# A change to a kernel

A Trainium2 kernel in raw Bass. Each change is traced through the code before it is run; then its result is given, and at the end why.

## The inputs

From the reference program:

~~~python
kernel_name = 'mk_gnn_preln_d4_gnn_r32_5c0426'
~~~

The reference program's inputs, by name, type and shape:

~~~text
x: float32 [3125, 128]
src: int32 [100000]
dst: int32 [100000]
L0_gnn_W: float32 [128, 128]
L0_gnn_b: float32 [128]
L1_gnn_Ws: float32 [3, 128, 128]
L1_gnn_Wd: float32 [3, 128, 128]
L1_gnn_att_s: float32 [3, 4, 32]
L1_gnn_att_d: float32 [3, 4, 32]
L1_gnn_b: float32 [3, 128]
L2_gnn_M_w: float32 [128, 256]
L2_gnn_M_b: float32 [128]
L2_gnn_U_w: float32 [128, 1664]
L2_gnn_U_b: float32 [128]
L2_gnn_bn_gamma: float32 [128]
L2_gnn_bn_beta: float32 [128]
L3_gnn_W1_neigh: float32 [128, 128]
L3_gnn_W1_root: float32 [128, 128]
L3_gnn_b1: float32 [128]
L3_gnn_W2_neigh: float32 [128, 128]
L3_gnn_W2_root: float32 [128, 128]
L3_gnn_b2: float32 [128]
~~~

## The kernel

This version passes the check below. Parts that the changes do not touch are left out, as marked.

~~~python
from contextlib import ExitStack
import concourse.bass as bass
from concourse import mybir
ALU = mybir.AluOpType
ACT = mybir.ActivationFunctionType
F32 = mybir.dt.float32
BF16 = mybir.dt.bfloat16
F16 = mybir.dt.float16
I32 = mybir.dt.int32
P = 128
D = 128
H = 4
C = D // H
HC = C + 1
GATW = H * HC
BIG = 1.5e38
NEG_SLOPE, GAT_EPS = 0.2, 1e-16
LN_EPS, BN_EPS, STD_EPS, PNA_DELTA = 1e-5, 1e-5, 1e-30, 2.5
GAT, PNA = "gat", "pna"
KINDS = [GAT, GAT, GAT, PNA]
SLOTS = 4
BT = 5
GAT_SMALL = 19
ROWS_SLOTS = 2
G, W = 512, 16
GJ = G // P
HOTS = 4
CONVS = 4
STATES = 6
DENSE_T = 32
class Pass:
    def __init__(self, number, kind, lane, before):
        self.number, self.kind = number, kind
        self.steps = 7 if kind == PNA else 14
        self.by_pe = {GAT: 1, PNA: 0}[kind]
# ... lines 36 to 39 left out
        self.table_w = H * HC + 2 * H if kind == GAT else D
        self.step_w = self.table_w
        self.state_w = {PNA: 4 * D, GAT: GATW + H}[kind]
# ... lines 43 to 52 left out
        self.splits0 = b.splits0 + (5 if b.by_pe else 0) if b else 0
        self.small0 = b.small0 + (GAT_SMALL * b.groups if b.kind == GAT else 0) if b else 0
        self.exps0 = b.exps0 + (b.groups if b.kind == GAT else 0) if b else 0
    def gathered(self, rnd):
        return self.gathers0 + self.by_dma * 16 + rnd * (self.by_dma * 16)
    def updated(self, rnd, s):
        n = self.group_updates
        return rnd * (SLOTS * n) + (self.steps0 + (s + 1) * n)
def build(nc, x, src, dst, W0, b0, Ws, Wd, att_s, att_d, gat_b, M_w, M_b, U_w, U_b, gamma, beta,
          W1n, W1r, b1, W2n, W2r, b2, out):
    N, E = x.shape[0], src.shape[0]
    NT = 25
    NN = P * NT
    NB = NT // BT
    TAIL = N - (NT - 1) * P
    MID = N // 2
    LANE = 784
    EP = P * LANE
    LAST_LANE = E - (P - 1) * LANE
# ... lines 72 to 74 left out
    CP = nC // 2
    nS = nC + nT - 1
    STEPS = -(-nS // STATES) * STATES
    QW = NT * W
    DUMP = nT + 4
    LAST_PAIR = E - (CP - 1) * 2 * G
    LATE = 96
# ... lines 82 to 84 left out
    NBK = len(blocks)
    TPB = DENSE_T * W // P
    def tiles(b):
        return range(TPB * b, min(TPB * b + TPB, NT))
    passes = []
    for n, kind in enumerate(KINDS):
        passes.append(Pass(n, kind, LANE, passes[-1] if passes else None))
    TW = max(p.table_w for p in passes)
    GMAX = max(NT * (2 * TW + D), max(SLOTS * p.steps * p.step_w for p in passes))
    RMAX = max(ROWS_SLOTS * p.steps * p.state_w for p in passes)
    with ExitStack() as ctx:
        def sb(name, shape, dt=F32):
            return ctx.enter_context(nc.sbuf_tensor(name, shape, dt))
        def ps(name, shape):
            return ctx.enter_context(nc.psum_tensor(name, shape, F32))
        def sem(name):
            return ctx.enter_context(nc.semaphore(name))
        table_d = {w: nc.dram_tensor(f"table{w}", (NN, w), F32).ap() for w in {p.table_w for p in passes}}
        rows_d = {w: nc.dram_tensor(f"rows{w}", (EP, w), F32).ap() for w in {p.state_w for p in passes}}
        start_ad_d = nc.dram_tensor("start_ad", (EP + NN, H), F32).ap()
        pe_src_d = nc.dram_tensor("pe_src_d", (LANE // 14 * P,), F16).ap()
        edge_d = nc.dram_tensor("edge_d", (nC, 3 * G), F16).ap()
        A_d = nc.dram_tensor("A_d", (DUMP + STEPS, P, QW), F32).ap()
        SIDE = GMAX + RMAX
        SIDE_W = max(LANE * H, NT * (GATW + H))
        TAB = SIDE + SIDE_W
        TAB_W = NT * 3 * TW // 2
        ROOT = TAB + TAB_W
        ABUF = DENSE_T * QW
        U = 2 * ABUF
        MB = U + NT * D
        BIGW = max(ROOT + NT * D, MB + 2 * DENSE_T * W)
        big = sb("big", [P, BIGW])
        xt = sb("xt", [P, NT, D])
        hT = sb("hT", [P, NT, P])
# ... lines 120 to 127 left out
        ident = sb("ident", [P, P])
        ident_h = sb("ident_h", [P, P], F16)
        ones = sb("ones", [P, P])
        before = sb("before", [P, P])
# ... lines 132 to 157 left out
        rowb = sb("rowb", [P, 10, D])
        B0, BG, BM, BU, BGAM, BBET, B1, B2 = 0, 1, 4, 5, 6, 7, 8, 9
# ... lines 160 to 170 left out
        Z = sb("Z", [P, 4 * D])
        sm = sb("sm", [P, 3, NT, 2 * H])
# ... lines 173 to 176 left out
        psT = [ps(f"psT{i}", [P, 512]) for i in range(2)]
        psY = [ps(f"psY{i}", [P, 512]) for i in range(2)]
# ... lines 179 to 185 left out
        ring = big[:, 0:SIDE]
        side = big[:, SIDE:SIDE + SIDE_W]
        table_s = big[:, TAB:TAB + TAB_W].bitcast(BF16).rearrange("p (t c w) -> p t c w", c=3, w=TW)
        root = big[:, ROOT:ROOT + NT * D].rearrange("p (t d) -> p t d", d=D)
# ... lines 190 to 194 left out
        def words(at, n):
            return big[:, at:at + n]
# ... lines 197 to 228 left out
        PS = LANE // 14
# ... lines 230 to 234 left out
        def gathered_rows(p, s):
            n = p.steps * p.step_w
            return ring[:, s * n:(s + 1) * n].rearrange("p (k w) -> p k w", w=p.step_w)
        def state_rows(p, r):
            n = p.steps * p.state_w
            return ring[:, GMAX + r * n:GMAX + (r + 1) * n].rearrange("p (k w) -> p k w", w=p.state_w)
        def ytab(p):
            return ring[:, 0:NT * p.table_w].rearrange("p (t w) -> p t w", w=p.table_w)
        aggT = ring[:, NT * 4 * D:NT * 4 * D + 8 * P].rearrange("p (a w) -> p a w", a=2)
        mean_sq = ring[:, NT * 4 * D + 8 * P:NT * 4 * D + 8 * P + BT * D].rearrange("p (t d) -> p t d", d=D)
        rest = ring[:, NT * (TW + D):NT * (2 * TW + D)].rearrange("p (t w) -> p t w", w=TW)
        assert NT * (2 * TW + D) <= GMAX and NT * 4 * D + 8 * P + BT * D <= SIDE and NT * 4 * D <= ABUF
        spans = [keep_all[:, 1, 1:LANE + 1], dst_i[:].bitcast(BF16)[:, 0:LANE],
                 dst_i[:].bitcast(BF16)[:, LANE:2 * LANE], span8[:]]
        def ends(p):
            return ring[:, 0:NT * p.state_w].rearrange("p (t w) -> p t w", w=p.state_w)
        def pick_t(t):
            return pick[:, P * t:P * t + P]
        ad_lane = side[:, 0:LANE * H].rearrange("p (j h) -> p j h", h=H)
        crossed = side[:, 0:NT * (GATW + H)].rearrange("p (t w) -> p t w", w=GATW + H)
        hbn = side[:, 0:NT * D].rearrange("p (t w) -> p t w", w=D)
        cleared, side_cleared = sem("cleared"), sem("side_cleared")
# ... lines 257 to 264 left out
        dve_chain = sem("dve_chain")
# ... lines 266 to 280 left out
        u_rdy = sem("u_rdy")
        hT_ps, hT_rdy = sem("hT_ps"), sem("hT_rdy")
        y_ps, y_rdy = sem("y_ps"), sem("y_rdy")
        table_out = sem("table_out")
# ... lines 285 to 295 left out
        hi_rdy, rest_rdy, mid_rdy, split_rdy = sem("hi_rdy"), sem("rest_rdy"), sem("mid_rdy"), sem("split_rdy")
# ... lines 297 to 311 left out
        node_ps, node_rdy = sem("node_ps"), sem("node_rdy")
        ends_in = [sem(f"ends_in{b}") for b in range(NB)]
        ga_in, ga_rdy = sem("ga_in"), sem("ga_rdy")
# ... lines 315 to 333 left out
        def dense_weights(m):
            if m == 0:
                return wT[:, 0, :], wT[:, 0, :]
            return w_sage[:, m - 1, 0:D], w_sage[:, m - 1, D:2 * D]
# ... lines 338 to 340 left out
            def by_tiles(dram, t0, t1):
                return dram[t0 * P:t1 * P, :].rearrange("(t p) w -> p t w", p=P)
# ... lines 343 to 377 left out
            def load_counts(m, b):
                a, n = blocks[b]
                at = NBK * m + b
                z = (at + 1) % 2
                if at >= 2:
                    sp.wait_ge(dense_ps, at - 1)
                if m == 0 and b >= 2:
                    sp.wait_ge(red_rdy, b - 1)
                sp.dma_start(abuf[z][:, 0:n, :], A_d[a:a + n, :, :].rearrange("b p q -> p b q")).then_inc(a_in[z], 16)
# ... lines 387 to 401 left out
                def broadcast(rnd, s):
                    sp.dma_start(src_bc[:, s % 2, :], pe_src_d[bass.ds(
                        rnd * (SLOTS * P) + s * P, P)].partition_broadcast(P)).then_inc(src_bc_in[s % 2], 16)
# ... lines 405 to 409 left out
                def store(rnd, final=False):
                    for s in range(SLOTS):
                        if p.by_pe and not (final and s >= SLOTS - 2):
                            sp.wait_ge(is_src_rdy, rnd * (p.hots * SLOTS) + (p.hots0 + p.hots * (s + 1)))
                            broadcast(rnd, s + 2)
                        sp.wait_ge(updated, p.updated(rnd, s))
                        sp.dma_start(lanes[:, bass.ds(rnd * (SLOTS * p.steps) + s * p.steps, p.steps), :],
                                     state_rows(p, s % ROWS_SLOTS)).then_inc(rows_out[s % ROWS_SLOTS], 16)
# ... lines 418 to 439 left out
        def _(pool):
# ... lines 441 to 468 left out
            for p in passes:
                g = p.number
                if p.kind == GAT:
# ... lines 472 to 476 left out
                    for t in range(NT):
                        pool.wait_ge(y_rdy, 2 * NT * p.number + 2 * (t + 1))
                        pool.indirect_dma_start(out=start_ad_d, out_offset=bass.IndirectOffsetOnAxis(
                            ap=start_i[:, t:t + 1], axis=0), in_=ytab(p)[:, t, GATW + H:GATW + 2 * H],
# ... lines 481 to 488 left out
                if p.by_pe:
                    pool.wait_ge(split_rdy, p.splits0 + 5)
                def gather(rnd):
                    for s in range(SLOTS):
# ... lines 493 to 516 left out
        def _(act):
            def deviations(n):
                for b in range(NB):
                    at = slice(BT * b, BT * (b + 1))
                    act.wait_ge(var_rdy, NB * n + b + 1)
                    nc.scalar.activation(rstd[:, at], mv[:, at, 1], ACT.Sqrt, bias=eps[:, 0:1]).then_inc(std_rdy, 1)
            def normalize(n):
                for b in range(NB):
                    act.wait_ge(norm_rdy, NB * n + b + 1)
                    for t in range(BT * b, BT * (b + 1)):
                        ins = nc.scalar.activation(u[:, t, :], xt[:, t, :], ACT.Relu, bias=shift[:, t:t + 1],
                                                   scale=rstd[:, t:t + 1])
                    ins.then_inc(u_rdy, 1)
            def keep_hT(stage):
                for b in range(7):
                    k = min(4, NT - 4 * b)
                    act.wait_ge(hT_ps, 7 * stage + b + 1)
                    nc.scalar.activation(hT[:, 4 * b:4 * b + k, :],
                                         psT[b % 2][:, 0:k * P].rearrange("f (t n) -> f t n", n=P),
                                         ACT.Relu).then_inc(hT_rdy, 1)
            def sums_out(m, b):
                at = NBK * m + b
                n = blocks[b][1] * W
                act.wait_ge(dense_ps, at + 1)
                if at >= 2:
                    act.wait_ge(node_out_ps, NT * ((at - 2) // NBK) + tiles((at - 2) % NBK)[-1] + 1)
                nc.scalar.copy(mb[at % 2][:, 0:n], psT[at % 2][:, 0:n]).then_inc(mb_rdy, 1)
            for to, frm in loads:
                act.dma_start(to, frm).then_inc(w_in, 16)
            act.wait_ge(part_rdy, 1)
            nc.scalar.copy(edge_s[:, :, 0, :], part_i[0].rearrange("p (a e) -> p a e", a=2)).then_inc(edge_rdy, 1)
            act.wait_ge(part_rdy, 2)
            nc.scalar.copy(edge_s[:, :, 2, :], part_i[3].rearrange("p (a e) -> p a e", a=2)).then_inc(edge_rdy, 1)
            deviations(0)
            normalize(0)
# ... lines 552 to 574 left out
            nc.scalar.activation(amp[:], deg[:], ACT.Ln, bias=1.0).then_inc(ln_rdy, 1)
            deviations(1)
            act.wait_ge(dense_ps, NBK)
            normalize(1)
            for p in passes:
                g = p.number
                keep_hT(p.number + 1)
                for b in range(6 if p.by_pe else 0):
                    w = p.table_w
                    if b < 5:
                        act.wait_ge(y_rdy, 2 * NT * p.number + 10 * (b + 1))
                        nc.scalar.copy(table_s[:, 5 * b:5 * b + 5, 0, 0:w], ytab(p)[:, 5 * b:5 * b + 5, :]).then_inc(hi_rdy, 1)
                    if b >= 1:
                        act.wait_ge(rest_rdy, p.splits0 + b)
                        nc.scalar.copy(table_s[:, 5 * b - 5:5 * b, 1, 0:w], rest[:, 5 * b - 5:5 * b, 0:w]).then_inc(mid_rdy, 1)
                def window(rnd, s):
                    at = bass.ds(rnd * (SLOTS * p.steps) + s * p.steps, p.steps)
                    z = s % SLOTS
                    nc.scalar.copy(src_win[:, z, 0:p.steps], src_i[:, at]).then_inc(src_rdy, 1)
                    nc.scalar.copy(keep_win[:, z, :, 0:p.steps], keep[:, :, at]).then_inc(keep_rdy, 1)
                def one_hots_read(rnd, s, final=False):
                    if p.by_pe and not (final and s == SLOTS):
                        act.wait_ge(fetched, rnd * SLOTS + (p.pe_groups0 + s + 1))
# ... lines 598 to 611 left out
                def group(rnd, s, final):
# ... lines 613 to 617 left out
                    if p.kind == GAT:
                        act.wait_ge(small, rnd * (GAT_SMALL * SLOTS) + (p.small0 + GAT_SMALL * s + 16))
                        nc.scalar.activation(cw_p, d_b[:], ACT.Exp).then_inc(exp_rdy, 1)
                        one_hots_read(rnd, s + 1, final)
                        if not (final and s >= SLOTS - 2):
# ... lines 623 to 640 left out
                if p.by_pe:
                    act.wait_ge(split_rdy, p.splits0 + 5)
                    act.wait_ge(table_out, 16 * NB * (p.number + 1))
                    one_hots(0, 0)
# ... lines 645 to 652 left out
                        group(rnd, s, False)
                for s in range(SLOTS):
                    group(p.rounds - 1, s, True)
                if p.kind == GAT:
                    act.wait_ge(laneE_in, g + 1)
                    nc.scalar.activation(lane_e[:], lane_e[:], ACT.Exp).then_inc(laneE_rdy, 1)
                    for b in range(NB):
                        at = slice(BT * b, BT * (b + 1))
                        act.wait_ge(ga_in, NB * g + b + 1)
                        nc.scalar.activation(sm[:, 1, at, :], sm[:, 1, at, :], ACT.Exp).then_inc(ga_rdy, 1)
                    if g == 2:
                        deviations(2)
                        normalize(2)
                else:
                    for t in range(NT):
                        if t % BT == 0:
# ... lines 669 to 673 left out
                        if t >= 2:
                            act.wait_ge(pna_ps, t - 1)
                        nc.scalar.copy(aggT[:, t % 2, :], psT[t % 2][:]).then_inc(aggT_rdy, 1)
                    for b in range(NB):
                        at = slice(BT * b, BT * (b + 1))
                        act.wait_ge(bn_dev, b + 1)
                        nc.scalar.activation(root[:, at, :], hbn[:, at, :], ACT.Square).then_inc(bn_sq_in, 1)
                    act.wait_ge(bn_var, 1)
                    nc.scalar.activation(bn[:, 2, :], bn[:, 1, :], ACT.Sqrt, bias=eps[:, 0:1]).then_inc(bn_std, 1)
# ... lines 683 to 692 left out
                    nc.scalar.copy(hT[:, TPB * v:TPB * v + k, :],
                                   [psL, psZ][v % 2][:, 0:k * P].rearrange("f (t n) -> f t n", n=P)).then_inc(h1T_rdy, 1)
            for b in range(NBK):
                sums_out(2, b)
        @block.tensor
        def _(pe):
            def to_features(stage):
                for b in range(7):
                    if b >= 2:
                        pe.wait_ge(hT_rdy, 7 * stage + b - 1)
                    pe.wait_ge(u_rdy, NB * stage + min(4 * b + 3, NT - 1) // BT + 1)
                    for t in range(4 * b, min(4 * b + 4, NT)):
                        ins = nc.tensor.transpose(psT[b % 2][:, (t % 4) * P:(t % 4 + 1) * P], u[:, t, :], ident[:])
                    ins.then_inc(hT_ps, 1)
            def neighbour_sums(m, b, rows):
                at = NBK * m + b
                n = blocks[b][1]
                pe.wait_ge(a_in[(at + 1) % 2], 16 * (at // 2 + 1))
                if at >= 2:
                    pe.wait_ge(mb_rdy, at - 1)
                for s in range(NT):
                    ins = nc.tensor.matmul(psT[at % 2][:, 0:n * W].rearrange("f (b w) -> f b w", w=W), rows[:, s, :],
                                           abuf[(at + 1) % 2][:, 0:n, W * s:W * s + W], start=(s == 0), stop=(s == NT - 1))
                ins.then_inc(dense_ps, 1)
            def node_outputs(m, b):
                at = NBK * m + b
                neigh, own = dense_weights(m)
                pe.wait_ge(mb_rdy, at + 1)
                for t in tiles(b):
                    i = NT * m + t
                    if i >= 2:
                        pe.wait_ge(node_out, i - 1)
                    k = t - TPB * b
                    nc.tensor.matmul(psY[i % 2][:, 0:D], mb[at % 2][:, k * P:(k + 1) * P], neigh, start=True, stop=True)
                    nc.tensor.matmul(psY[i % 2][:, D:2 * D], hT[:, t, :], own, start=True, stop=True).then_inc(node_out_ps, 1)
            pe.wait_ge(const_rdy, 9)
            pe.wait_ge(marks_rdy, 1)
# ... lines 730 to 771 left out
            pe.wait_ge(dl_rdy, 1)
            nc.tensor.transpose(psH[:, 0:P], dlast[:, 0, :], ident[:]).then_inc(dl_ps, 1)
            pe.wait_ge(pe_cols, 1)
            nc.tensor.transpose(psS[0:PS, 0:P], lane_x[:, 0, 0:PS], ident[:]).then_inc(pe_src_ps, 1)
            pe.wait_ge(pe_src_rdy, 1)
            pe.wait_ge(hT_rdy, 7)
            for b in range(NBK + 1):
                if b < NBK:
# ... lines 780 to 793 left out
            nc.tensor.matmul(psS[:, 64:64 + NT], before[:], deg[:], start=True, stop=True)
            nc.tensor.matmul(psS[:, 96:96 + NT], ones[:], deg[:], start=True, stop=True).then_inc(total_ps, 1)
            pe.wait_ge(pick_rdy, NBK)
            for t in range(NT):
                ins = nc.tensor.matmul(psH[:, t:t + 1], pick_t(t), ones[:, 0:1], start=True, stop=True)
            ins.then_inc(cross_ps, 1)
            pe.wait_ge(node_out, NT)
            for p in passes:
                g = p.number
                to_features(p.number + 1)
                w = w_att[:, g, :] if p.kind == GAT else wT[:, 1:3, :].rearrange("p a d -> p (a d)")
                for t in range(NT):
                    pe.wait_ge(hT_rdy, 7 * (p.number + 1) + t // 4 + 1)
                    if t >= 2:
                        pe.wait_ge(y_rdy, 2 * NT * p.number + 2 * (t - 1))
                    nc.tensor.matmul(psY[t % 2][:, 0:w.shape[1]], hT[:, t, :], w, start=True, stop=True).then_inc(y_ps, 1)
                def fetch(rnd):
                    for s in range(SLOTS):
                        if type(rnd) is not int or rnd > 0 or s > 1:
                            pe.wait_ge(fetched_rdy, rnd * SLOTS + (p.pe_groups0 + s - 1))
                        for t in range(NT):
                            pe.wait_ge(is_src_rdy, rnd * (p.hots * SLOTS) + (p.hots0 + p.hots * s + t * p.hots // NT + 1))
                            ins = nc.tensor.matmul(psY[s % 2][:, 0:3 * p.table_w], is_src[:, t, 0:P],
                                                   table_s[:, t, :, :].rearrange("p c w -> p (c w)"),
                                                   start=(t == 0), stop=(t == NT - 1))
                        ins.then_inc(fetched, 1)
                pe.wait_ge(y_rdy, 2 * NT * (p.number + 1))
                if p.kind == PNA:
                    for t in range(NT):
                        if t >= 2:
                            pe.wait_ge(own_rdy, t - 1)
                        nc.tensor.matmul(psY[t % 2][:, 0:D], hT[:, t, :], wT[:, 3, :], start=True, stop=True).then_inc(own_ps, 1)
                    pe.wait_ge(own_rdy, NT)
                if p.by_pe:
                    pe.wait_ge(split_rdy, p.splits0 + 5)
                    fetch(0)
                    with pe.Fori(1, p.rounds, 1) as rnd:
# ... lines 831 to 845 left out
                for t in range(NT):
                    if t >= 2:
                        pe.wait_ge(node_rdy, NT * p.number + t - 1)
                    nc.tensor.matmul(psY[t % 2][:, 0:p.state_w], pick_t(t), Z[:, 0:p.state_w],
                                     start=True, stop=True).then_inc(node_ps, 1)
                if p.kind == PNA:
                    pe.wait_ge(node_rdy, NT * (p.number + 1))
                    def node_sum(t):
                        n = P if t < NT - 1 else TAIL
                        pe.wait_ge(pna_rdy, t + 1)
                        return nc.tensor.matmul(psS[:, 0:D], ones[0:n, :], hbn[0:n, t, :], start=(t == 0), stop=(t == NT - 1))
# ... lines 857 to 887 left out
            def back_to_features(b):
                bank = [psL, psZ][b % 2]
                if b >= 2:
                    pe.wait_ge(h1T_rdy, b - 1)
                pe.wait_ge(h1_rdy, tiles(b)[-1] + 1)
                for t in tiles(b):
                    k = t - TPB * b
                    ins = nc.tensor.transpose(bank[:, k * P:(k + 1) * P], h1[:, t, :], ident[:])
                ins.then_inc(h1T_ps, 1)
# ... lines 897 to 910 left out
        def _(dve):
            v = nc.vector
            chain = [0]
            def link(ins):
                chain[0] += 1
                ins.then_inc(dve_chain, 1)
                dve.wait_ge(dve_chain, chain[0])
            def over_heads(a, n):
                return a.unsqueeze(len(a.shape)).broadcast_to(list(a.shape) + [n])
            def over_feats(a):
                return a.unsqueeze(2).broadcast_to([P, a.shape[1], D])
            def over_tiles(a, n):
                return a.unsqueeze(1).broadcast_to([P, n, D])
            def moments(b):
                for t in range(BT * b, BT * (b + 1)):
                    ins = v.bn_stats(stats[:, t, :], xt[:, t, :])
                link(ins)
                for t in range(BT * b, BT * (b + 1)):
                    ins = v.bn_aggr(mv[:, t, :], stats[:, t, :])
                ins.then_inc(var_rdy, 1)
            def scales(norm):
                for b in range(NB):
                    at = slice(BT * b, BT * (b + 1))
                    dve.wait_ge(std_rdy, NB * norm + b + 1)
                    link(v.reciprocal(rstd[:, at], rstd[:, at]))
                    v.scalar_tensor_tensor(shift[:, at], mv[:, at, 0], -1.0, rstd[:, at],
                                           ALU.mult, ALU.mult).then_inc(norm_rdy, 1)
# ... lines 938 to 946 left out
            def fields():
                dve.wait_ge(dst_g_in, 48)
                v.tensor_single_scalar(part_i[0], dst_g, 4, op=ALU.arith_shift_right).then_inc(part_rdy, 1)
                v.tensor_single_scalar(part_i[1], dst_g, W - 1, op=ALU.bitwise_and).then_inc(field_rdy, 1)
                dve.wait_ge(src_g_in, 48)
                v.tensor_single_scalar(part_i[3], src_g, P - 1, op=ALU.bitwise_and).then_inc(part_rdy, 1)
                v.tensor_single_scalar(part_i[2], src_g, 7, op=ALU.arith_shift_right).then_inc(field_rdy, 1)
                dve.wait_ge(field_rdy, 1)
                v.tensor_scalar(dlow, part_i[1], 1.0, None, ALU.add).then_inc(field_rdy, 1)
                dve.wait_ge(field_rdy, 3)
                v.scalar_tensor_tensor(edge_s[:, :, 1, :], part_i[2].rearrange("p (a e) -> p a e", a=2), float(W),
                                       dlow.rearrange("p (a e) -> p a e", a=2), ALU.mult, ALU.add).then_inc(edge_rdy, 1)
# ... lines 959 to 983 left out
            def columns():
                dve.wait_ge(edge_t_in, 64)
                for k in range(4):
                    v.scalar_tensor_tensor(q_t[:, k, :], edge_t[:, k, 0, :], T_c[:, k:k + 1], edge_t[:, k, 1, :],
                                           ALU.is_equal, ALU.mult).then_inc(q_rdy, 1)
                for k in range(4):
                    dve.wait_ge(qT_ps, k + 1)
                    v.tensor_copy(qT[:, :, k * P:(k + 1) * P],
                                  psT[0][:].rearrange("p (j t) -> p j t", j=GJ)).then_inc(qT_rdy, 1)
            def counts():
                link(v.memset(state_a[:, STATES - 1, :], 0.0))
                def hots(t):
                    if t >= HOTS:
                        dve.wait_ge(conv_ps, t - HOTS + 1)
                    v.tensor_tensor(hot_l[:, t % HOTS, :, :].rearrange("p j (l c) -> p j l c", c=2),
                                    iota_l.rearrange("p (l c) -> p l c", c=2).unsqueeze(1).broadcast_to([P, GJ, P // 2, 2]),
                                    loT[:, :, t, :].unsqueeze(2).broadcast_to([P, GJ, P // 2, 2]), ALU.is_equal)
                    for j in range(GJ - 1):
                        ins = v.tensor_scalar(hot_q[:, t % HOTS, j, :], iota_q, qT[:, j, t:t + 1], None, ALU.is_equal)
                    ins.then_inc(hot_v, 1)
# ... lines 1004 to 1017 left out
            def weights():
                for b in range(4):
                    dve.wait_ge(wT_ps, b + 1)
                    v.tensor_copy(wT[:, 4 * b:4 * b + 4, :],
                                  psT[b % 2][:].rearrange("p (k d) -> p k d", d=D)).then_inc(wT_rdy, 1)
                dve.wait_ge(w_in, 16 * len(loads))
                link(v.tensor_tensor(att_sb[:, 0, :, :], att_sb[:, 0, :, :], w_att[:, :, 0:D], ALU.mult))
                link(v.tensor_tensor(att_sb[:, 1, :, :], att_sb[:, 1, :, :], w_d, ALU.mult))
                for k in range(2):
                    for n in range(3):
                        link(v.reduce_sum(w_att[:, n, D + H * k:D + H * (k + 1)],
                                          att_sb[:, k, n, :].rearrange("p (h c) -> p h c", h=H), mybir.AxisListType.X))
# ... lines 1030 to 1070 left out
            def degrees(b):
                n = blocks[b][1]
                dve.wait_ge(a_in[(b + 1) % 2], 16 * (b // 2 + 1))
                if b >= 2:
                    dve.wait_ge(deg_ps, b - 1)
                v.reduce_sum(reds[b % 2][:, 0:n * W].rearrange("p (b w) -> p b w", w=W),
                             abuf[(b + 1) % 2][:, 0:n, :].rearrange("p b (s w) -> p b w s", w=W),
                             mybir.AxisListType.X).then_inc(red_rdy, 1)
# ... lines 1079 to 1125 left out
                    while normed < NB and BT * normed + BT - 1 <= tiles(b - 1)[-1]:
                        dve.wait_ge(node_out, BT * (normed + 1))
                        moments(normed)
                        normed += 1
            dve.wait_ge(pick_rdy, NBK)
            v.tensor_copy(tmp[:, 0, :], deg[:]).then_inc(deg_rdy, 1)
            scales(1)
            dve.wait_ge(total_ps, 1)
            link(v.tensor_tensor_scan(tmp[:, 0, :], ones[:, 0:NT], psS[:, 96:96 + NT], 0.0, ALU.mult, ALU.add))
            link(v.tensor_tensor(tmp[:, 0, :], tmp[:, 0, :], psS[:, 96:96 + NT], ALU.subtract))
            link(v.tensor_tensor(start[:], tmp[:, 0, :], psS[:, 64:64 + NT], ALU.add))
            link(v.tensor_tensor(last[:], start[:], deg[:], ALU.add))
            link(v.tensor_scalar(tmp[:, 1, :], last[:], -1.0, 0.0, ALU.add, ALU.max))
# ... lines 1139 to 1149 left out
            link(v.tensor_scalar(amp[:], amp[:], 1.0 / PNA_DELTA, None, ALU.mult))
            dve.wait_ge(cross_ps, 1)
            link(v.tensor_scalar(cbias[:], psH[:, 0:NT], -1.0, BIG, ALU.add, ALU.mult))
            for p in passes:
                g = p.number
                y = ytab(p)
                if p.kind == GAT:
                    link(v.memset(y[:, :, C:GATW:HC], 1.0))
                w = p.table_w
                def split(b):
                    if p.by_pe and 1 <= b <= 5:
                        at = slice(5 * b - 5, 5 * b)
                        dve.wait_ge(hi_rdy, p.splits0 + b)
                        dve.wait_ge(y_rdy, 2 * NT * p.number + 10 * b)
                        v.tensor_tensor(rest[:, at, 0:w], y[:, at, :], table_s[:, at, 0, 0:w], ALU.subtract).then_inc(rest_rdy, 1)
                    if p.by_pe and b >= 2:
                        at = slice(5 * b - 10, 5 * b - 5)
                        dve.wait_ge(mid_rdy, p.splits0 + b - 1)
                        v.tensor_tensor(table_s[:, at, 2, 0:w], rest[:, at, 0:w], table_s[:, at, 1, 0:w],
                                        ALU.subtract).then_inc(split_rdy, 1)
                if p.kind == PNA:
                    dve.wait_ge(hT_ps, 7 * (p.number + 2))
                for t in range(NT):
                    dve.wait_ge(y_ps, NT * p.number + t + 1)
                    pt = psY[t % 2]
                    if p.kind == GAT:
                        v.tensor_copy(y[:, t, 0:GATW].rearrange("p (h c) -> p h c", h=H)[:, :, 0:C],
                                      pt[:, 0:D].rearrange("p (h c) -> p h c", h=H)).then_inc(y_rdy, 1)
                        v.tensor_copy(y[:, t, GATW:GATW + 2 * H], pt[:, D:D + 2 * H]).then_inc(y_rdy, 1)
                    else:
                        v.tensor_copy(y[:, t, :], pt[:, 0:D]).then_inc(y_rdy, 1)
                        v.tensor_tensor(root[:, t, :], pt[:, D:2 * D], rowb[:, BM, :], ALU.add).then_inc(y_rdy, 1)
                    if t % 5 == 4:
                        split(t // 5)
                split(5)
                split(6)
                if p.kind == GAT:
                    dve.wait_ge(ad_in, 16 * (g + 1))
                    link(v.tensor_tensor(ad_lane, ad_lane, over_heads(fresh[:], H), ALU.mult))
                    dve.wait_ge(ad_first_in, 16 * (g + 1))
                    link(v.tensor_copy(ad_lane[:, 0, :], ad_first[:, GATW + H:GATW + 2 * H]))
                    for h in range(H):
# ... lines 1192 to 1196 left out
                if p.kind == PNA:
                    dve.wait_ge(y_rdy, 2 * NT * (p.number + 1))
                    link(v.tensor_tensor(root[:], root[:], over_feats(has[:]), ALU.mult))
                    link(v.tensor_tensor(xt[:], xt[:], over_tiles(rowb[:, BBET, :], NT), ALU.add))
                    for t in range(NT):
                        dve.wait_ge(own_ps, t + 1)
                        v.tensor_tensor(hbn[:, t, :], psY[t % 2][:, 0:D], rowb[:, BU, :], ALU.add).then_inc(own_rdy, 1)
                    dve.wait_ge(own_rdy, NT)
                if p.number:
# ... lines 1206 to 1209 left out
                def group(rnd, s, final=False):
# ... lines 1211 to 1224 left out
                    if p.kind == GAT:
                        s0 = p.small0 + GAT_SMALL * s
                        sat = rnd * (GAT_SMALL * SLOTS)
                        def after(n):
                            dve.wait_ge(small, sat + (s0 + n))
                        edges = bass.ds(rnd * (SLOTS * p.steps) + s * p.steps, p.steps)
                        e = e_b[:, 0:p.steps, :]
                        v.tensor_tensor(e, rows[:, :, GATW:GATW + H], ad_lane[:, edges, :], ALU.add).then_inc(small, 1)
                        after(1)
                        v.scalar_tensor_tensor(e, e, NEG_SLOPE, e, ALU.mult, ALU.max).then_inc(small, 1)
                        frm = e_b
                        for i in range(4):
# ... lines 1237 to 1240 left out
                            v.tensor_tensor(far_b[:, 0:n, :], frm[:, far:far + n, :], over_heads(linked, H),
                                            ALU.min).then_inc(small, 1)
                            after(3 + 2 * i)
                            v.tensor_tensor(top_b[:, 0:n, :], frm[:, 0:n, :], far_b[:, 0:n, :], ALU.max).then_inc(small, 1)
# ... lines 1245 to 1255 left out
                    if p.kind == GAT:
# ... lines 1257 to 1264 left out
                        v.tensor_tensor(state[:, 0, 0:GATW].rearrange("p (h c) -> p h c", h=H),
                                        prev[0][:, 0:GATW].rearrange("p (h c) -> p h c", h=H),
                                        over_heads(cw_p[:, 0, :], HC), ALU.mult).then_inc(updated, 1)
                        dve.wait_ge(updated, at + (n0 + 1))
                        v.tensor_tensor(state[:, 0, 0:GATW], state[:, 0, 0:GATW], rows[:, 0, 0:GATW],
                                        ALU.add).then_inc(updated, 1)
                        for k in range(1, p.steps):
                            dve.wait_ge(updated, at + (n0 + k + 1))
                            v.scalar_tensor_tensor(state[:, k, 0:GATW], prev[k][:, 0:GATW], kw[:, 0, k:k + 1],
                                                   rows[:, k, 0:GATW], ALU.mult, ALU.add).then_inc(updated, 1)
                    else:
                        for k in range(p.steps):
# ... lines 1277 to 1281 left out
                            v.scalar_tensor_tensor(state[:, k, 2 * D:4 * D], prev[k][:, 2 * D:4 * D], kw[:, 1, k:k + 1],
                                                   psR[k][:, D:3 * D], ALU.min, ALU.max).then_inc(updated, 1)
                for s in range(SLOTS):
                    group(0, s)
# ... lines 1286 to 1291 left out
                if p.kind == GAT:
# ... lines 1293 to 1313 left out
                    link(v.tensor_copy(z[:, :, C:HC], heads[1][:, :, 0:1]))
                    v.tensor_copy(Z[:, GATW:GATW + H], heads[2][:, :, 0]).then_inc(Z_rdy, 1)
                else:
                    dve.wait_ge(laneT_ps, p.number + 1)
                    for k in range(4):
                        f, o0, o1 = (same[:, 0, :], ALU.mult, ALU.add) if k < 2 else (same[:, 1, :], ALU.min, ALU.max)
                        ins = v.tensor_tensor_scan(lane_s[:, k, :], f, psL[:, k * P:(k + 1) * P], 0.0, o0, o1)
                    ins.then_inc(laneS_rdy, 1)
                    dve.wait_ge(laneZ_ps, p.number + 1)
                    v.tensor_copy(Z[:, 0:p.state_w], psZ[:, 0:p.state_w]).then_inc(Z_rdy, 1)
                en = ends(p)
                def node_states(b):
                    dve.wait_ge(ends_in[b], 16 * BT * (p.number + 1))
                    for t in range(BT * b, BT * (b + 1)):
                        dve.wait_ge(node_ps, NT * p.number + t + 1)
                        pt = psY[t % 2]
                        if p.kind == GAT:
                            v.tensor_copy(crossed[:, t, :], pt[:, 0:p.state_w]).then_inc(node_rdy, 1)
                        else:
                            v.tensor_tensor(en[:, t, 0:2 * D], pt[:, 0:2 * D], en[:, t, 0:2 * D], ALU.add)
                            v.scalar_tensor_tensor(en[:, t, 2 * D:4 * D], pt[:, 2 * D:4 * D], cbias[:, t:t + 1],
                                                   en[:, t, 2 * D:4 * D], ALU.add, ALU.max).then_inc(node_rdy, 1)
                    dve.wait_ge(node_rdy, NT * p.number + BT * (b + 1))
                    if p.kind == GAT:
                        at = slice(BT * b, BT * (b + 1))
                        me, mc = en[:, at, GATW:GATW + H], crossed[:, at, GATW:GATW + H]
                        link(v.tensor_tensor(sm[:, 0, at, 0:H], mc, over_heads(cbias[:, at], H), ALU.add))
                        link(v.tensor_tensor(sm[:, 0, at, H:2 * H], sm[:, 0, at, 0:H], me, ALU.max))
                        link(v.tensor_tensor(sm[:, 1, at, 0:H], me, sm[:, 0, at, H:2 * H], ALU.subtract))
                        v.tensor_tensor(sm[:, 1, at, H:2 * H], sm[:, 0, at, 0:H], sm[:, 0, at, H:2 * H],
                                        ALU.subtract).then_inc(ga_in, 1)
                def layer_out(b):
                    at = slice(BT * b, BT * (b + 1))
                    e, x_, r_ = en[:, at, :], xt[:, at, :], root[:, at, :]
                    if p.kind == GAT:
                        dve.wait_ge(ga_rdy, NB * g + b + 1)
                        c_ = crossed[:, at, :]
                        es = e[:, :, 0:GATW].rearrange("p t (h c) -> p t h c", h=H)
# ... lines 1352 to 1362 left out
                        if g < 2:
                            v.tensor_tensor(ub, ub, over_tiles(rowb[:, BG + g, :], BT), ALU.add).then_inc(u_rdy, 1)
                        else:
                            link(v.tensor_tensor(x_, x_, ub, ALU.add))
# ... lines 1367 to 1419 left out
_INS = ["x", "src", "dst", "L0_gnn_W", "L0_gnn_b", "L1_gnn_Ws", "L1_gnn_Wd", "L1_gnn_att_s", "L1_gnn_att_d", "L1_gnn_b",
        "L2_gnn_M_w", "L2_gnn_M_b", "L2_gnn_U_w", "L2_gnn_U_b", "L2_gnn_bn_gamma", "L2_gnn_bn_beta",
        "L3_gnn_W1_neigh", "L3_gnn_W1_root", "L3_gnn_b1", "L3_gnn_W2_neigh", "L3_gnn_W2_root", "L3_gnn_b2"]
def kernel(**inputs):
# ... lines 1424 to 1429 left out
    for name in _INS:
        a = _np.ascontiguousarray(inputs[name])
        arrays[f"in_{name}_dram"] = a
        args.append(nc.dram_tensor(f"in_{name}_dram", a.shape, _mybir.dt.from_np(a.dtype), kind="ExternalInput").ap())
    x = inputs["x"]
    args.append(nc.dram_tensor("out_0_dram", tuple(x.shape), _mybir.dt.float32, kind="ExternalOutput").ap())
# ... lines 1436 to 1439 left out
~~~

## The check

Each version is built for the chip and then run in the instruction-level simulator with its race detector on. The run must end, and the outputs must be finite and agree with the reference within bounds. A version can fail by a data race, a semaphore race, a deadlock, NaN or inf, wrong values, a read of memory that it has not written, or a refusal by the build. The simulator fills memory that was never written with NaN and refuses most reads of bytes that still belong to an earlier tile.

## Change 1, to the kernel above

~~~diff
--- before.py
+++ after.py
@@ -247,7 +247,9 @@
         spans = [keep_all[:, 1, 1:LANE + 1], dst_i[:].bitcast(BF16)[:, 0:LANE],
                  dst_i[:].bitcast(BF16)[:, LANE:2 * LANE], span8[:]]
         def ends(p):
-            return ring[:, 0:NT * p.state_w].rearrange("p (t w) -> p t w", w=p.state_w)
+            at = GMAX if p.kind == GAT else 0
+            return ring[:, at:at + NT * p.state_w].rearrange("p (t w) -> p t w", w=p.state_w)
+        assert NT * (GATW + H) <= RMAX
         def pick_t(t):
             return pick[:, P * t:P * t + P]
         ad_lane = side[:, 0:LANE * H].rearrange("p (j h) -> p j h", h=H)
@@ -527,13 +529,19 @@
                         ins = nc.scalar.activation(u[:, t, :], xt[:, t, :], ACT.Relu, bias=shift[:, t:t + 1],
                                                    scale=rstd[:, t:t + 1])
                     ins.then_inc(u_rdy, 1)
+            def keep_batch(stage, b):
+                k = min(4, NT - 4 * b)
+                act.wait_ge(hT_ps, 7 * stage + b + 1)
+                nc.scalar.activation(hT[:, 4 * b:4 * b + k, :],
+                                     psT[b % 2][:, 0:k * P].rearrange("f (t n) -> f t n", n=P),
+                                     ACT.Relu).then_inc(hT_rdy, 1)
             def keep_hT(stage):
                 for b in range(7):
-                    k = min(4, NT - 4 * b)
-                    act.wait_ge(hT_ps, 7 * stage + b + 1)
-                    nc.scalar.activation(hT[:, 4 * b:4 * b + k, :],
-                                         psT[b % 2][:, 0:k * P].rearrange("f (t n) -> f t n", n=P),
-                                         ACT.Relu).then_inc(hT_rdy, 1)
+                    keep_batch(stage, b)
+            def largest(g, b):
+                at = slice(BT * b, BT * (b + 1))
+                act.wait_ge(ga_in, NB * g + b + 1)
+                nc.scalar.activation(sm[:, 1, at, :], sm[:, 1, at, :], ACT.Exp).then_inc(ga_rdy, 1)
             def sums_out(m, b):
                 at = NBK * m + b
                 n = blocks[b][1] * W
@@ -578,15 +586,39 @@
             normalize(1)
             for p in passes:
                 g = p.number
-                keep_hT(p.number + 1)
-                for b in range(6 if p.by_pe else 0):
-                    w = p.table_w
-                    if b < 5:
-                        act.wait_ge(y_rdy, 2 * NT * p.number + 10 * (b + 1))
-                        nc.scalar.copy(table_s[:, 5 * b:5 * b + 5, 0, 0:w], ytab(p)[:, 5 * b:5 * b + 5, :]).then_inc(hi_rdy, 1)
-                    if b >= 1:
-                        act.wait_ge(rest_rdy, p.splits0 + b)
-                        nc.scalar.copy(table_s[:, 5 * b - 5:5 * b, 1, 0:w], rest[:, 5 * b - 5:5 * b, 0:w]).then_inc(mid_rdy, 1)
+                w = p.table_w
+                def rows_of(b):
+                    for t in range(4 * b, min(4 * b + 4, NT)):
+                        act.wait_ge(y_ps, NT * p.number + t + 1)
+                        y, pt = ytab(p), psY[t % 2]
+                        nc.scalar.copy(y[:, t, 0:GATW].rearrange("p (h c) -> p h c", h=H)[:, :, 0:C],
+                                       pt[:, 0:D].rearrange("p (h c) -> p h c", h=H)).then_inc(y_rdy, 1)
+                        nc.scalar.copy(y[:, t, GATW:GATW + 2 * H], pt[:, D:D + 2 * H]).then_inc(y_rdy, 1)
+                def high(b):
+                    act.wait_ge(y_rdy, 2 * NT * p.number + 10 * (b + 1))
+                    nc.scalar.copy(table_s[:, 5 * b:5 * b + 5, 0, 0:w], ytab(p)[:, 5 * b:5 * b + 5, :]).then_inc(hi_rdy, 1)
+                def middle(b):
+                    act.wait_ge(rest_rdy, p.splits0 + b + 1)
+                    nc.scalar.copy(table_s[:, 5 * b:5 * b + 5, 1, 0:w], rest[:, 5 * b:5 * b + 5, 0:w]).then_inc(mid_rdy, 1)
+                if p.kind == GAT:
+                    for b in range(8):
+                        if g and 1 <= b <= 3:
+                            largest(g - 1, b + 1)
+                        if b < 7:
+                            keep_batch(p.number + 1, b)
+                        if b >= 1:
+                            rows_of(b - 1)
+                            if b >= 2 and b != 6:
+                                high(b - 2 if b < 6 else 4)
+                    for b in range(NB):
+                        middle(b)
+                else:
+                    keep_hT(p.number + 1)
+                    for b in range(NB + 1 if p.by_pe else 0):
+                        if b < NB:
+                            high(b)
+                        if b >= 1:
+                            middle(b - 1)
                 def window(rnd, s):
                     at = bass.ds(rnd * (SLOTS * p.steps) + s * p.steps, p.steps)
                     z = s % SLOTS
@@ -656,10 +688,8 @@
                 if p.kind == GAT:
                     act.wait_ge(laneE_in, g + 1)
                     nc.scalar.activation(lane_e[:], lane_e[:], ACT.Exp).then_inc(laneE_rdy, 1)
-                    for b in range(NB):
-                        at = slice(BT * b, BT * (b + 1))
-                        act.wait_ge(ga_in, NB * g + b + 1)
-                        nc.scalar.activation(sm[:, 1, at, :], sm[:, 1, at, :], ACT.Exp).then_inc(ga_rdy, 1)
+                    for b in range(NB if g == 2 else 2):
+                        largest(g, b)
                     if g == 2:
                         deviations(2)
                         normalize(2)
@@ -696,14 +726,16 @@
                 sums_out(2, b)
         @block.tensor
         def _(pe):
+            def to_features_batch(stage, b):
+                if b >= 2:
+                    pe.wait_ge(hT_rdy, 7 * stage + b - 1)
+                pe.wait_ge(u_rdy, NB * stage + min(4 * b + 3, NT - 1) // BT + 1)
+                for t in range(4 * b, min(4 * b + 4, NT)):
+                    ins = nc.tensor.transpose(psT[b % 2][:, (t % 4) * P:(t % 4 + 1) * P], u[:, t, :], ident[:])
+                ins.then_inc(hT_ps, 1)
             def to_features(stage):
                 for b in range(7):
-                    if b >= 2:
-                        pe.wait_ge(hT_rdy, 7 * stage + b - 1)
-                    pe.wait_ge(u_rdy, NB * stage + min(4 * b + 3, NT - 1) // BT + 1)
-                    for t in range(4 * b, min(4 * b + 4, NT)):
-                        ins = nc.tensor.transpose(psT[b % 2][:, (t % 4) * P:(t % 4 + 1) * P], u[:, t, :], ident[:])
-                    ins.then_inc(hT_ps, 1)
+                    to_features_batch(stage, b)
             def neighbour_sums(m, b, rows):
                 at = NBK * m + b
                 n = blocks[b][1]
@@ -800,13 +832,19 @@
             pe.wait_ge(node_out, NT)
             for p in passes:
                 g = p.number
-                to_features(p.number + 1)
                 w = w_att[:, g, :] if p.kind == GAT else wT[:, 1:3, :].rearrange("p a d -> p (a d)")
-                for t in range(NT):
-                    pe.wait_ge(hT_rdy, 7 * (p.number + 1) + t // 4 + 1)
-                    if t >= 2:
-                        pe.wait_ge(y_rdy, 2 * NT * p.number + 2 * (t - 1))
-                    nc.tensor.matmul(psY[t % 2][:, 0:w.shape[1]], hT[:, t, :], w, start=True, stop=True).then_inc(y_ps, 1)
+                if g:
+                    pe.wait_ge(node_rdy, NT * g)
+                for b in range(8):
+                    if b < 7:
+                        to_features_batch(p.number + 1, b)
+                    if b >= 1:
+                        pe.wait_ge(hT_rdy, 7 * (p.number + 1) + b)
+                        for t in range(4 * b - 4, min(4 * b, NT)):
+                            if t >= 2:
+                                pe.wait_ge(y_rdy, 2 * NT * p.number + 2 * (t - 1))
+                            nc.tensor.matmul(psY[t % 2][:, 0:w.shape[1]], hT[:, t, :], w,
+                                             start=True, stop=True).then_inc(y_ps, 1)
                 def fetch(rnd):
                     for s in range(SLOTS):
                         if type(rnd) is not int or rnd > 0 or s > 1:
@@ -1153,7 +1191,7 @@
             for p in passes:
                 g = p.number
                 y = ytab(p)
-                if p.kind == GAT:
+                if p.kind == GAT and g == 0:
                     link(v.memset(y[:, :, C:GATW:HC], 1.0))
                 w = p.table_w
                 def split(b):
@@ -1169,20 +1207,15 @@
                                         ALU.subtract).then_inc(split_rdy, 1)
                 if p.kind == PNA:
                     dve.wait_ge(hT_ps, 7 * (p.number + 2))
-                for t in range(NT):
+                for t in range(NT if p.kind == PNA else 0):
                     dve.wait_ge(y_ps, NT * p.number + t + 1)
                     pt = psY[t % 2]
-                    if p.kind == GAT:
-                        v.tensor_copy(y[:, t, 0:GATW].rearrange("p (h c) -> p h c", h=H)[:, :, 0:C],
-                                      pt[:, 0:D].rearrange("p (h c) -> p h c", h=H)).then_inc(y_rdy, 1)
-                        v.tensor_copy(y[:, t, GATW:GATW + 2 * H], pt[:, D:D + 2 * H]).then_inc(y_rdy, 1)
-                    else:
-                        v.tensor_copy(y[:, t, :], pt[:, 0:D]).then_inc(y_rdy, 1)
-                        v.tensor_tensor(root[:, t, :], pt[:, D:2 * D], rowb[:, BM, :], ALU.add).then_inc(y_rdy, 1)
-                    if t % 5 == 4:
+                    v.tensor_copy(y[:, t, :], pt[:, 0:D]).then_inc(y_rdy, 1)
+                    v.tensor_tensor(root[:, t, :], pt[:, D:2 * D], rowb[:, BM, :], ALU.add).then_inc(y_rdy, 1)
+                    if t % 5 == 4 and t < NT - 1:
                         split(t // 5)
-                split(5)
-                split(6)
+                for b in range(NB - 1 if p.kind == PNA else 0, NB + 2):
+                    split(b)
                 if p.kind == GAT:
                     dve.wait_ge(ad_in, 16 * (g + 1))
                     link(v.tensor_tensor(ad_lane, ad_lane, over_heads(fresh[:], H), ALU.mult))
@@ -1322,14 +1355,18 @@
                     dve.wait_ge(laneZ_ps, p.number + 1)
                     v.tensor_copy(Z[:, 0:p.state_w], psZ[:, 0:p.state_w]).then_inc(Z_rdy, 1)
                 en = ends(p)
+                if p.kind == GAT:
+                    if g < 2:
+                        link(v.memset(ytab(p)[:, :, C:GATW:HC], 1.0))
+                    for t in range(NT):
+                        dve.wait_ge(node_ps, NT * p.number + t + 1)
+                        v.tensor_copy(crossed[:, t, :], psY[t % 2][:, 0:p.state_w]).then_inc(node_rdy, 1)
                 def node_states(b):
                     dve.wait_ge(ends_in[b], 16 * BT * (p.number + 1))
-                    for t in range(BT * b, BT * (b + 1)):
+                    for t in range(BT * b, BT * (b + 1) if p.kind == PNA else BT * b):
                         dve.wait_ge(node_ps, NT * p.number + t + 1)
                         pt = psY[t % 2]
-                        if p.kind == GAT:
-                            v.tensor_copy(crossed[:, t, :], pt[:, 0:p.state_w]).then_inc(node_rdy, 1)
-                        else:
+                        if p.kind == PNA:
                             v.tensor_tensor(en[:, t, 0:2 * D], pt[:, 0:2 * D], en[:, t, 0:2 * D], ALU.add)
                             v.scalar_tensor_tensor(en[:, t, 2 * D:4 * D], pt[:, 2 * D:4 * D], cbias[:, t:t + 1],
                                                    en[:, t, 2 * D:4 * D], ALU.add, ALU.max).then_inc(node_rdy, 1)
~~~

### Trace

1. The hunks in order.
 - `ends(p)`: the GAT view moves from ring word 0 to word `GMAX`, with an assert against `RMAX`.
 - ACT helpers: `keep_batch` and `largest` are factored out (hT, psT, hT_ps, hT_rdy; sm, ga_in, ga_rdy).
 - ACT pass loop: for GAT, ACT now evacuates psY into `ytab` and increments y_rdy, interleaved with `keep_batch`, `largest` and `high`; `middle` follows.
 - ACT pass tail: only `largest` 0 and 1 run when g < 2, all five when g = 2.
 - PE: `to_features_batch`, a wait on `node_rdy, NT * g`, and transposes interleaved with the y matmuls.
 - DVE pass head: the ones memset runs at g == 0 only, the GAT evacuation is gone, and the `split` loop changes.
 - DVE pass tail: a ones memset for the next pass when g < 2, and all 25 `crossed` copies before `node_states`.

2. Layout. GAT has table_w = 4*33 + 8 = 140 and state_w = 132 + 4 = 136. GMAX is max(25*(280+128), 4*14*140) = 10200 words, and RMAX is max(2*14*136, 2*7*512) = 7168. `ends` takes 25*136 = 3400 words, 10200 to 13600, so the assert holds. `ytab` is 0 to 3500 and `rest` is 6700 to 10200. The next pass's y and rest rows therefore miss the old ends.

3. Does `ends` overwrite a state row still needed? Slot 1 starts at 10200 + 1904 = 12104, and its last step (k = 13) is at 12104 + 1768 = 13872. `ends` stops at 13600, so the lane's final row survives. Earlier rows were read by DVE as `prev` and by the stores, which `rows_out` counts. The wait in front of the ends load is in an omitted part, so that one point stays unjudged. The size question closes.

4. ACT evacuation, operands. ScalarE may read PSUM fp32 and write SBUF; `pt[:, 0:D]` viewed as 4 by 32 matches the 4 by 32 destination, and 8 columns go to 132:140. Legal. Each t adds 2 to y_rdy, as before.

5. `high` timing. b = 2 follows rows_of(0) and rows_of(1), tiles 0 to 7, and high(0) needs y_rdy 10. b = 3 has 12 tiles and needs 10; b = 4 has 16 and needs 15; b = 5 has 20 and needs 20; b = 6 is skipped; b = 7 has 25 and runs high(4). The counts are all reached by earlier ACT instructions, so no self-deadlock exists here.

6. Does the PE/ACT interleave lock up? PE b = 0 transposes batch 0; b = 1 transposes batch 1, then waits hT_rdy 7*stage + 1 and does y tiles 0 to 3. ACT b = 0 keeps batch 0; b = 1 keeps batch 1, then evacuates tiles 0 to 3. PE batch 2 waits hT_rdy for batch 0. Matmul t = 2 waits y_rdy 2*(1), that is tile 0 evacuated. At the end, PE b = 7 does tile 24 and ACT b = 7 evacuates it. It progresses.

7. `largest` ordering. For g = 1, ACT did largest(0, 0) and (0, 1) in pass 0's tail, then keep 0, then largest(0, 2) before keep 1. PE batch 1 (tiles 4 to 7) needs two `layer_out` batches, which need ga_rdy up to 2. Batch 2 (tiles 8 to 11) needs three, and largest 2 has run. Batch 3 reaches tile 15, so it needs four, with largest 3 run at b = 2. Batch 4 reaches tile 19, still four; batch 5 needs five, with largest 4 run at b = 3. The DVE loop around `layer_out` is left out; nothing printed forms a cycle through `largest`.

8. psY between passes. `node_rdy, NT * g` makes PE wait until all `crossed` copies have left psY before the next y matmul. For p = 0, `pe.wait_ge(node_out, NT)` covers the previous use. The bank question closes on those lines.

9. y_rdy now has ACT as producer in GAT and DVE in PNA. In pass 3 DVE waits `y_ps` above 75, and that y matmul follows PE's earlier waits on the GAT evacuations. The counts do not mix.

10. The ones columns, for g = 1 and 2. `link(v.memset(ytab(p)[:, :, C:GATW:HC], 1.0))` sits before the node_rdy copies and `link` waits for its completion. PE waits `node_rdy, NT * g` before its first y matmul, and ACT waits y_ps before any y use. So memset, node_rdy, y_ps and `high` form a chain.

11. The ones columns, for g = 0. What orders DVE's memset before ACT's `nc.scalar.copy(table_s[..., 0, 0:w], ytab(p)[:, 5 * b:5 * b + 5, :])`? That copy reads all 140 columns, the ones at 32, 65, 98 and 131 among them. In the old code its wait on y_rdy was met by DVE copies issued after the linked memset. Now `y_rdy` is met by ACT's own `rows_of`, which says nothing of DVE.

12. Other paths for step 11. Before high(0), ACT waits hT_ps and y_ps (PE), norm_rdy and dense_ps. norm_rdy comes from `scales(1)`, which DVE issues before the total_ps wait, the start/last chain, the amp scaling, the cross_ps wait, cbias and only then the memset. PE's last waits are `pick_rdy`, `node_out, NT`, u_rdy (ACT's normalize), hT_rdy (ACT) and y_rdy (ACT). node_out is already awaited by DVE itself in the `moments` loop, before `scales(1)`, so its increments precede the memset. With `if g:` false at g = 0, PE has no node_rdy wait either.

13. ACT's first wait in the pass for something DVE does after the memset is `rest_rdy` in `middle`, and that comes after all five `high` calls. So the memset write and the `high` reads are ordered by no semaphore. The Trainium skill states that the engines are independent and synchronise only through semaphores, and that unsynchronised access to the same memory is a hazard. The ACT path through 25 normalizations, transposes and matmuls may be slower than DVE's chain, but that is timing, not order.

14. Remaining places. The DVE split loop for GAT runs b = 0 to 6, with split(0) empty, and covers rest for five batches and split_rdy five times. For PNA it is t-driven for 0 to 3, then 4 to 6, with by_pe 0 so nothing is emitted. The `crossed` copies run for 25 tiles before `node_states`, whose GAT loop is empty. These are consistent.

15. Weighing. The layout, counts and interleave hold. The single fault found is the first pass's ones memset, whose order to ACT was carried by the DVE-produced y_rdy that this change moves to ACT. The later passes received a chain through node_rdy; pass 0 did not. If the reads came first the values would be stale too, but the unordered pair exists on every schedule. A data race reported on the `ytab` ones columns in pass 0 is forecast.

Verdict before the run: it fails with a data race (chance of passing: 17 in 100).

### Result

The version failed with a data race.

~~~text
RaceCondition: Single-core race (core 0)
READ(big) without proper synchronization with prior op WRITE(big) which is DVE instruction #2358, but this READ is only synchronized with DVE instructions through #2340. The current op is SDMA packets on HWDGE queue of SP (qSPDynamicHW) engines 0,1,2,3,4,5,6,7,8,9,10,11,12,13,14,15 (#423 on engine 0).
Prior Instruction I-18370 : DVE Memset wait:S[dve_chain]>=184 out=[dt.float32@big_set+32:[[29824, 128], [140, 25], [33, 4]]] mode=Const constant=1065353216  update:S[dve_chain]++1
Current Instruction I-254 :  SP DMACopy wait:S[y_rdy]>=10 out=[dt.float32@table140_set:[[140, 128], [17920, 5], [1, 140]]] in=[dt.float32@big_set:[[29824, 128], [140, 5], [1, 140]]] queue=qSPDynamicHW mode=Copy oob_is_err=True cce_op=AluOpType.bypass single_packet=False ant_dge_precooked=True  update:S[table_out]+=16
~~~

## Trying a fix

Steps 11 to 13 found it: DVE memset #2358 has no order to readers of `ytab`. The message catches SP's table DMA, whose `y_rdy>=10` reaches DVE only through #2340. ACT must await the memset before its first `y_rdy` increment, which covers every reader.

~~~diff
--- before.py
+++ after.py
@@ -282,4 +282,5 @@
         var_rdy, std_rdy, norm_rdy = sem("var_rdy"), sem("std_rdy"), sem("norm_rdy")
         u_rdy = sem("u_rdy")
+        ones_rdy = sem("ones_rdy")
         hT_ps, hT_rdy = sem("hT_ps"), sem("hT_rdy")
         y_ps, y_rdy = sem("y_ps"), sem("y_rdy")
@@ -608,4 +609,6 @@
                             keep_batch(p.number + 1, b)
                         if b >= 1:
+                            if g == 0 and b == 1:
+                                act.wait_ge(ones_rdy, 1)
                             rows_of(b - 1)
                             if b >= 2 and b != 6:
@@ -1193,5 +1196,5 @@
                 y = ytab(p)
                 if p.kind == GAT and g == 0:
-                    link(v.memset(y[:, :, C:GATW:HC], 1.0))
+                    v.memset(y[:, :, C:GATW:HC], 1.0).then_inc(ones_rdy, 1)
                 w = p.table_w
                 def split(b):
~~~

Every `y_rdy` increment of pass 0 now follows the memset and the DVE work before it, so SP, Pool and ACT's `high` are ordered; DVE's own `split` reads come after `hi_rdy`. The printed DVE waits before the memset need only work ahead of the pass, so no cycle is expected. Remaining risks are one more semaphore and a later fault around the moved `ends`, whose load is left out. Chance of passing: 77 in 100.

The patched version deadlocked.

~~~text
DeadlockException: Deadlock detected!
simulate(): machine quiescent with 25 timeline(s) still parked — deadlock:
  core 0 I-12924: parked on DeviceAcquire { device: Engine { engine: PE, component: WAIT_STAGE }, role: OTHER, parts: DeviceParts { mask: 65535, mode: 0 } }
  core 0 I-12924: parked on SemWait { wait: SyncWait { sync_type: semaphore, id: 165, ant_name: Some("y_rdy"), wait_mode: sem_ge_imm, wait_value: Some(152), wait_reg: None }, receive_overhead_ns: 29 }
  core 0 I-12926: parked on DeviceAcquire { device: Engine { engine: PE, component: WAIT_STAGE }, role: OTHER, parts: DeviceParts { mask: 65535, mode: 0 } }
  core 0 I-12928: parked on DeviceAcquire { device: Engine { engine: PE, component: WAIT_STAGE }, role: OTHER, parts: DeviceParts { mask: 65535, mode: 0 } }
[cut]
~~~

### A second try, on top of the first

The race no longer shows and the run goes further; another fault it hid now stops it. PE is parked on `y_rdy` 152. That is `2 * NT * p.number + 2 * (t - 1)` with p.number 3 and t 2, in the PNA pass. There DVE alone raises `y_rdy`, and first waits `hT_ps` at 7 * 5 = 35, likely because its writes to `root` fall on `u`. The interleave of change 1 has PE issue batches 0 and 1, reaching 30, then matmuls; tile 2 waits for DVE while batches 2 to 6 stand behind it. Step 6 followed only the GAT cycle. DVE's wait must stay, so PE has to issue all seven batches before the PNA matmuls; GAT keeps the interleave. The listing is cut after its first PE timelines.

~~~diff
--- before.py
+++ after.py
@@ -839,6 +839,8 @@
                 if g:
                     pe.wait_ge(node_rdy, NT * g)
+                if p.kind == PNA:
+                    to_features(p.number + 1)
                 for b in range(8):
-                    if b < 7:
+                    if b < 7 and p.kind == GAT:
                         to_features_batch(p.number + 1, b)
                     if b >= 1:
~~~

ACT's `keep_hT` frees the two `psT` banks without needing `y_rdy`, so PE reaches `hT_ps` 35, DVE starts, and tile 2 gets its count; 152 then follows from two DVE increments. The PNA order is again that of the passing kernel. The three GAT passes have already run to the fourth without a report. What remains is the PNA tail, where only the printed loops around `node_states` changed form. Chance of passing: 90 in 100.

The patched version passed the check.

The pass confirms both cures together: pass 0's ones columns are ordered before ACT raises `y_rdy`, and PNA's matmuls follow all seven transpose batches. The second try's hunk was not run alone, and the patched version was not run on a chip. Given up are PNA's interleave and, in pass 0, any evacuation ahead of the memset, which the original kernel did not allow either. The first try's "no cycle is expected" missed PNA's. "likely because its writes to `root` fall on `u`" guesses at left-out layout, and "DVE's wait must stay" rests on that guess; the repair keeps the wait and needs neither. "PE has to issue all seven batches before the PNA matmuls" asks slightly more than the cycle does: the matmuls of tiles 0 and 1 wait on no `y_rdy`, so only those from tile 2 on must follow the seventh batch.

## Why change 1 failed

Before the change, DVE's copies raised `y_rdy` after the linked memset, so a wait on that count also covered the ones columns. A semaphore orders only what stands before its increment. That rule is the checker's; the Trainium skill's overview agrees that engines synchronise only through semaphores, so a chip could store stale ones columns (not run).

The deadlock has its own rule: an engine's wait cannot be met by work that stands behind another wait in the same cycle. The old order, all transposes and then the matmuls, kept PNA clear of it.

The trace in hindsight. The forecast was right. Steps 11 to 13 decided it, naming ACT's `high` as reader; the message names SP's table store, whose lines are left out, with the same `y_rdy` gap.

Step 6, "It progresses.", is false for PNA, as the first try's deadlock showed. Step 15, "The layout, counts and interleave hold.", is false for the same reason: the interleave does not hold there.

Steps 3 and 7 leaned on left-out lines; the patched version, which keeps that `ends` layout and those `largest` calls, passed the simulator.

To carry over. When evacuation, or any other work that raises a semaphore, moves to another engine, list every write and every read that the old engine's semaphore also ordered, such as a preceding memset, and check each reader of that semaphore. When a loop is interleaved for several pass kinds, run each kind's waits through it.
